# Layer-normalised linear attention followed by a feed-forward layer with routed low-rank experts

A Trainium2 kernel in raw Bass, and a series of changes to it. Each change is traced through the code, then its result is given.

The kernel processes 2048 tokens as sixteen 128-row tiles, then as four groups of 512. Stage 1 normalises and transposes each tile, forms keys, values and low-rank products, accumulates key-value sums, and stores split tokens and stacked low-rank rows (`zt`) to DRAM scratch. A short second stage folds the output projection into per-batch matrices `m_h` and `m_l`. The group loops then compute queries, denominators and attention, and after that the gated feed-forward layer. Every engine runs its own instruction stream, SBUF regions are reused between stages through explicit offsets, and counting semaphores supply all order between engines and transfers.

## The inputs

The reference program's inputs, by name, type and shape:

~~~text
L0_attn_x: float32 [2, 1024, 512]
L0_attn_wq: float32 [512, 512]
L0_attn_bq: float32 [512]
L0_attn_wk: float32 [512, 512]
L0_attn_bk: float32 [512]
L0_attn_wv: float32 [512, 512]
L0_attn_bv: float32 [512]
L0_attn_wo: float32 [512, 512]
L0_attn_bo: float32 [512]
L0_ffn_W_router: float32 [512, 8]
L0_ffn_W_gate: float32 [512, 1376]
L0_ffn_W_up: float32 [512, 1376]
L0_ffn_W_down: float32 [1376, 512]
L0_ffn_sA_gate: float32 [512, 8]
L0_ffn_sB_gate: float32 [8, 1376]
L0_ffn_sA_up: float32 [512, 8]
L0_ffn_sB_up: float32 [8, 1376]
L0_ffn_sA_down: float32 [1376, 8]
L0_ffn_sB_down: float32 [8, 512]
L0_ffn_A_gate: float32 [8, 512, 8]
L0_ffn_B_gate: float32 [8, 8, 1376]
L0_ffn_A_up: float32 [8, 512, 8]
L0_ffn_B_up: float32 [8, 8, 1376]
L0_ffn_A_down: float32 [8, 1376, 8]
L0_ffn_B_down: float32 [8, 8, 512]
L0_ffn_expert_bias: float32 [8]
~~~

## The kernel

This version passes the check below. Parts that the changes do not touch are left out, as marked.

~~~python
import math
from contextlib import ExitStack
import concourse.bass as bass
from concourse import mybir
ALU = mybir.AluOpType
ACT = mybir.ActivationFunctionType
AXX = mybir.AxisListType.X
F32 = mybir.dt.float32
F32R = mybir.dt.float32r
P = 128
BATCH, SEQ, D = 2, 1024, 512
TOK = BATCH * SEQ
KD = D // P
TILES = TOK // P
TB = SEQ // P
GT = 4
GN = GT * P
GROUPS = TOK // GN
GB = GROUPS // BATCH
HEADS, DK = 16, 32
E, R = 8, 8
TOP_K = 2
ER = E * R
DFF = 1376
FC = -(-DFF // P)
NZ = 2 * ER + 2 * R + E
AUG = P + 1
UPW = 2 * KD * P
UPB = 2 * 2 * P
UPC = UPW + UPB
DNC = D + ER + R
SH = ER
SL = ER + R
SH2 = 96
EPS_LN, EPS = 1e-5, 1e-8
RSCALE = 1.0 / R
INPUTS = {
# ... lines 38 to 42 left out
def program(nc, dram, out, scr_hi, scr_lo, scr_z, scr_att):
    ctx = ExitStack()
    with ctx:
        def sem(name):
            return ctx.enter_context(nc.semaphore(name))
        def sb(name, shape, dt=F32):
            return ctx.enter_context(nc.sbuf_tensor(name, shape, dt))
        ident = sb("ident_sb", [P, P])
        wtok = sb("wtok", [P, TILES, E])
        bdn = sb("bdn", [P, 2, D], F32R)
        up_raw = sb("up_raw", [P, FC, UPC])
        dn_raw = sb("dn_raw", [P, FC, DNC])
# ... lines 55 to 59 left out
        base = -(-nc.sbuf_base // 32) * 32
        place = [base]
        def at(name, shape, dt=F32):
            size = 4 * math.prod(shape[1:])
            t = nc.alloc_sbuf_tensor_at(name, shape, dt, offset=place[0])
            place[0] += -(-size // 32) * 32
            assert place[0] <= nc.sbuf_usable_end, (name, place[0])
            return t
        x3_h = at("x3_h", [P, KD, GN], F32R)
        x3_l = at("x3_l", [P, KD, GN], F32R)
        m_h = at("m_h", [P, BATCH, KD, D], F32R)
        wq_at = place[0]
        wq_h = at("wq_h", [P, KD, D], F32R)
        wq_l = at("wq_l", [P, KD, D], F32R)
        qrelu = at("qrelu", [P, GN])
        qexp = at("qexp", [P, 2, GN])
        den = qexp[:, 0, :]
        m_l_at = place[0]
        m_l = at("m_l", [P, BATCH, KD, D], F32R)
        ksel = at("ksel", [P, BATCH, KD, HEADS])
        hrow = at("hrow", [P, KD, P], F32R)
        qf_at = place[0]
        qf = at("qf", [P, KD, GN])
        qn_h = at("qn_h", [P, KD, GN], F32R)
        qn_l = at("qn_l", [P, KD, GN], F32R)
        end_at = place[0]
        kcur = at("kcur", [P, KD, HEADS])
        rr = at("rr", [P, GN], F32R)
        x3r = at("x3r", [P, 2, D])
        place[0] = qf_at
        kvm = at("kvm", [P, KD, P])
        kvt_h = at("kvt_h", [P, KD, P], F32R)
        kvt_l = at("kvt_l", [P, KD, P], F32R)
        wo_h = at("wo_h", [P, KD, D], F32R)
        wo_l = at("wo_l", [P, KD, D], F32R)
        assert place[0] <= end_at - 4 * 4 * P
        place[0] = m_l_at
        w_raw = at("w_raw", [P, 2, KD, D])
        raw_end = place[0]
        place[0] = end_at
        hmask = at("hmask", [P, P])
        hcol = at("hcol", [P, KD, HEADS])
        hrow_raw = at("hrow_raw", [P, KD, P])
        bdn_raw = at("bdn_raw", [P, 2, D])
        place[0] = base
        wk_h = at("wk_h", [P, KD, D], F32R)
        wk_l = at("wk_l", [P, KD, D], F32R)
        wv_h = at("wv_h", [P, KD, D], F32R)
        wv_l = at("wv_l", [P, KD, D], F32R)
        a_h = at("a_h", [P, KD, NZ], F32R)
        a_l = at("a_l", [P, KD, NZ], F32R)
# ... lines 111 to 114 left out
        xn = at("xn", [P, D])
        assert place[0] <= m_l_at
        place[0] = raw_end
        xin = at("xin", [P, 2, D])
        kb = at("kb", [P, D])
# ... lines 120 to 169 left out
        bank = [ctx.enter_context(nc.psum_tensor(f"bank{i}", [P, 512], F32)) for i in range(2)]
        pair = ctx.enter_context(nc.psum_tensor("bank23", [P, 2, 512], F32))
        bank += [pair[:, 0, :], pair[:, 1, :]]
        bank += [ctx.enter_context(nc.psum_tensor(f"bank{i}", [P, 512], F32)) for i in range(4, 8)]
# ... lines 174 to 210 left out
        zt_ready = sem("zt_ready")
        zt_done = sem("zt_done")
        scr_x = [sem("scr_x_even"), sem("scr_x_odd")]
        scr_zd = sem("scr_zd")
        dve1 = sem("dve1")
        act1 = sem("act1")
# ... lines 217 to 220 left out
        kvm_done = sem("kvm_done")
        kvt_ready = sem("kvt_ready")
        kvt_h_done = sem("kvt_h_done")
        kvt_l_done = sem("kvt_l_done")
        m_ready = sem("m_ready")
        m_h_done = sem("m_h_done")
        m_l_done = sem("m_l_done")
        w2_h = sem("w2_h")
        w2_l = sem("w2_l")
        x3_in = sem("x3_in")
        q_ready = sem("q_ready")
        qrelu_done = sem("qrelu_done")
        qmax_done = sem("qmax_done")
        qexp_done = sem("qexp_done")
        q_done = sem("q_done")
        kcur_done = sem("kcur_done")
        den_ready = sem("den_ready")
        rden_done = sem("rden_done")
        rr_h = sem("rr_h")
        rr_done = sem("rr_done")
        exp_ready = sem("exp_ready")
        qn_done = sem("qn_done")
        qnh_done = sem("qnh_done")
        qnl_done = sem("qnl_done")
        att_ready = sem("att_ready")
        x3r_in = [sem("x3r_even"), sem("x3r_odd")]
        xbo_done = sem("xbo_done")
        att_done = sem("att_done")
        att_out = sem("att_out")
        x4_in = sem("x4_in")
        z4_in = sem("z4_in")
# ... lines 252 to 274 left out
        out_done = sem("out_done")
        def wait(eng, s, value):
            if not isinstance(value, int) or value > 0:
                eng.wait_ge(s, value)
        def tiles(eng, body):
            body(0, 0, 0)
            with eng.Fori(0, TILES // 2 - 2) as p:
                body(2 * p + 1, p, 1)
                body(2 * p + 2, p + 1, 0)
            for t in range(TILES - 3, TILES):
                body(t, t // 2, t % 2)
        def ahead(t, n):
            return not isinstance(t, int) or t + n < TILES
        block = ctx.enter_context(nc.Block())
        @block.sync
        def _(sp):
            def load_x(t, s):
                sp.dma_start(xin[:, s, :], dram["x"][bass.ds(t * P, P), :]).then_inc(xin_done[s], 16)
            load_x(0, 0)
            load_x(1, 1)
# ... lines 295 to 298 left out
            def x3_load(g):
                sp.dma_start(x3_h[:].bitcast(F32), scr_hi[:, :, bass.ds(g * GN, GN)]).then_inc(x3_in, 16)
                sp.dma_start(x3_l[:].bitcast(F32), scr_lo[:, :, bass.ds(g * GN, GN)]).then_inc(x3_in, 16)
            def store_z(t):
                sp.wait_ge(zt_done, t + 1)
                sp.dma_start(scr_z[:, :, bass.ds(t * P, P)], zt[:].bitcast(F32)).then_inc(scr_zd, 16)
            def stage1(t, s, more=True):
                if more:
                    sp.wait_ge(ln_done, t + 1)
                    load_x(t + 2, s)
                sp.wait_ge(xtl, t + 1)
                sp.dma_start(scr_hi[:, :, bass.ds(t * P, P)], xt_h[:, s].bitcast(F32)).then_inc(scr_x[s], 16)
                sp.dma_start(scr_lo[:, :, bass.ds(t * P, P)], xt_l[:, s].bitcast(F32)).then_inc(scr_x[s], 16)
            stage1(0, 0)
            for dst, name in ((hmask, "headmask"), (hcol, "headcol"), (hrow_raw, "headrow"), (bdn_raw, "b_dn")):
# ... lines 314 to 326 left out
            stage1(TILES - 1, 1, more=False)
            sp.wait_ge(z_ready, TILES)
            for s in range(2):
                sp.wait_ge(scr_x[s], 32 * TILES // 2)
            x3_load(0)
            store_z(TILES - 2)
            store_z(TILES - 1)
            def x4_load(g):
                for i, src in enumerate((scr_hi, scr_lo)):
                    sp.dma_start(x4[:, bass.ds(g % 2, 1), i].rearrange("p o k n -> p (o k) n").bitcast(F32),
                                 src[:, :, bass.ds(g * GN, GN)]).then_inc(x4_in, 16)
            def x3r_load(t, s):
                sp.dma_start(x3r[:, s, :], dram["x"][bass.ds(t * P, P), :]).then_inc(x3r_in[s], 16)
            def att_store(g, more):
                for j in range(GT):
                    t = g * GT + j
                    sp.wait_ge(att_done, t + 1)
                    sp.dma_start(scr_att[bass.ds(t * P, P), :], x3r[:, j % 2, :]).then_inc(att_out, 16)
                    sp.wait_ge(att_out, 16 * (t + 1))
                    if more or j + 2 < GT:
                        x3r_load(t + 2, j % 2)
# ... lines 348 to 361 left out
            def z4_load(g):
                sp.dma_start(z4[:].bitcast(F32), scr_z[:, :, bass.ds(g * GN, GN)]).then_inc(z4_in, 16)
            def res_load(g):
                sp.dma_start(res[:], scr_att[bass.ds(g * GN, GN), :].rearrange("(j p) n -> p j n", p=P)).then_inc(res_in, 16)
            def store(g):
                for j in range(GT):
                    sp.wait_ge(o_done, g * GT + j + 1)
                    sp.dma_start(out[bass.ds((g * GT + j) * P, P), :], res[:, j, :]).then_inc(out_done, 16)
            z4_load(0)
            res_load(0)
# ... lines 372 to 380 left out
            store(GROUPS - 1)
            sp.wait_ge(out_done, 16 * TILES)
        @block.gpsimd
        def _(pool):
            for dst, name in ((bk_b, "bk"), (bv_b, "bv"), (bo_b, "bo"), (eb_b, "ebias")):
# ... lines 386 to 388 left out
            pool.dma_start(bq_c[:], dram["bq"]).then_inc(consts_in, 16)
            nc.gpsimd.memset(epsln[:], EPS_LN)
            nc.gpsimd.memset(mhalf[:], -0.5).then_inc(pool1, 1)
            pool.wait_ge(pool1, 1)
            def rstd_of(t):
                pool.wait_ge(ln_stats, t + 1)
                nc.gpsimd.tensor_tensor(vare[:], mv[:, 1:2], epsln[:], ALU.add).then_inc(pool1, 1)
                pool.wait_ge(pool1, t + 2)
                nc.gpsimd.tensor_tensor(rstd[:], vare[:], mhalf[:], ALU.pow).then_inc(ln_rstd, 1)
            rstd_of(0)
            with pool.Fori(1, FC + 1) as t:
                rstd_of(t)
                pool.dma_start(up_raw[:, bass.ds(t - 1, 1)], dram["ffn_up"][:, bass.ds(t - 1, 1)]).then_inc(up_in, 16)
                pool.dma_start(dn_raw[:, bass.ds(t - 1, 1)], dram["ffn_dn"][:, bass.ds(t - 1, 1)]).then_inc(dn_in, 16)
            with pool.Fori(FC + 1, TILES) as t:
                rstd_of(t)
            def key_sums(g):
                wait(pool, den_ready, g)
                nc.gpsimd.tensor_copy(kcur[:], ksel[:, bass.ds(g // GB, 1)].rearrange("p o k n -> p (o k) n")
                                      ).then_inc(kcur_done, 1)
            def residual(g):
                for j in range(GT):
                    pool.wait_ge(x3r_in[j % 2], 16 * (2 * g + j // 2 + 1))
                    nc.gpsimd.tensor_tensor(x3r[:, j % 2, :], x3r[:, j % 2, :], bo_b[:], ALU.add).then_inc(xbo_done, 1)
            pool.wait_ge(bdn_done, 1)
            pool.wait_ge(m_l_done, BATCH * KD)
            key_sums(0)
            with pool.Fori(1, GROUPS) as g:
                key_sums(g)
                residual(g - 1)
            residual(GROUPS - 1)
        @block.scalar
        def _(act):
            def round_to(dst, src):
                return nc.scalar.activation(dst, src, ACT.Copy)
            def shared_cols(st):
                return st[:, :, 1, SH:].rearrange("p a (b c) -> p a b c", c=32)[:, :, :, 0:R]
            def tokens_hi(t, s, uses):
                act.wait_ge(xt_ready, t + 1)
                wait(act, scr_x[s], 32 * uses)
                round_to(xt_h[:, s].rearrange("p k n -> p (k n)"), ps_xt[:]).then_inc(xth, 1)
            def lora_out(t):
                act.wait_ge(zt_ready, t + 1)
                act.wait_ge(scr_zd, 16 * (t + 1))
                round_to(zt[:].rearrange("p k n -> p (k n)"), ps_zt[:]).then_inc(zt_done, 1)
            def stage1(t, half, s):
                act.wait_ge(kb_done, t + 1)
                nc.scalar.activation(krelu[:], kb[:], ACT.Relu, scale=-1.0).then_inc(act1, 1)
                act.wait_ge(act1, t + 1)
                wait(act, kf_done, t)
                nc.scalar.activation(kexp[:], krelu[:], ACT.Exp, scale=-1.0).then_inc(kexp_done, 1)
                if ahead(t, 1):
                    tokens_hi(t + 1, 1 - s, half + s)
                act.wait_ge(v_ready, t + 1)
                round_to(vf[:, s, :, 0:P], ps_v[:].rearrange("p (k n) -> p k n", n=P)).then_inc(vf_done, 1)
                act.wait_ge(zraw_done, t + 1)
                nc.scalar.activation(rexp[:], zraw[:, NZ - E:], ACT.Exp, scale=-1.0).then_inc(rexp_done, 1)
                if not (isinstance(t, int) and t == 0):
                    lora_out(t - 1)
                act.wait_ge(zf_done, t + 1)
                round_to(zst[:, :, :, 0:ER], zf[:].unsqueeze(2).to_broadcast([P, 2, 2, ER]))
                round_to(shared_cols(zst), zs[:].unsqueeze(2).to_broadcast([P, 2, 2, R])).then_inc(zhi_done, 1)
            act.sem_inc(scr_zd, 16)
            tokens_hi(0, 0, 0)
            act.wait_ge(wk_in, 16)
            round_to(wk_h[:], w_raw[:, 0]).then_inc(wset_h, 1)
            act.wait_ge(wv_in, 16)
            round_to(wv_h[:], w_raw[:, 1]).then_inc(wset_h, 1)
            act.wait_ge(a_in, 16)
            round_to(a_h[:], a_raw[:]).then_inc(wset_h, 1)
            act.wait_ge(cleared, 1)
            tiles(act, stage1)
            lora_out(TILES - 1)
            act.wait_ge(s2_in, 96)
            act.wait_ge(kv_ready, TILES)
            act.wait_ge(kvm_done, 1)
            round_to(wo_h[:], w_raw[:, 0]).then_inc(w2_h, 1)
            for b in range(BATCH):
                act.wait_ge(kvt_ready, b + 1)
                wait(act, m_ready, b * KD)
                round_to(kvt_h[:].rearrange("p k n -> p (k n)"), ps_zt[:]).then_inc(kvt_h_done, 1)
                if b == 0:
                    round_to(wq_h[:], w_raw[:, 1]).then_inc(w2_h, 1)
                for c in range(KD):
                    act.wait_ge(m_ready, b * KD + c + 1)
                    round_to(m_h[:, b, c], [ps_k, ps_v][c % 2][:]).then_inc(m_h_done, 1)
            round_to(hrow[:], hrow_raw[:]).then_inc(w2_h, 1)
            round_to(bdn[:], bdn_raw[:]).then_inc(w2_h, 1)
            def queries(g):
                for c in range(KD):
                    n = g * KD + c
                    act.wait_ge(q_ready, n + 1)
                    wait(act, qexp_done, n)
                    nc.scalar.activation(qrelu[:], ps_q[c % 2][:], ACT.Relu, scale=-1.0,
                                         bias=nbq[:, c:c + 1]).then_inc(qrelu_done, 1)
                    act.wait_ge(qrelu_done, n + 1)
                    wait(act, q_done, n - 1)
                    nc.scalar.activation(qexp[:, c % 2, :], qrelu[:], ACT.Exp, scale=-1.0).then_inc(qexp_done, 1)
            def normalised(g):
                act.wait_ge(rden_done, g + 1)
                round_to(rr[0:HEADS, :], den[0:HEADS, :]).then_inc(rr_h, 1)
                wait(act, att_ready, g * GT)
                for c in range(KD):
                    act.wait_ge(qn_done, g * KD + c + 1)
                    round_to(qn_h[:, c, :], qf[:, c, :]).then_inc(qnh_done, 1)
            act.wait_ge(m_l_done, BATCH * KD)
            act.wait_ge(rr_clear, 1)
# ... lines 496 to 500 left out
            def split_up(c, s, through):
                act.wait_ge(u_ready, through + 1)
                round_to(up_h[:, s, :], up_raw[:, bass.ds(c, 1), :].rearrange("p o n -> p (o n)")).then_inc(uph_done, 1)
            def split_dn(c, s, through):
                act.wait_ge(d_done, through + 1)
                round_to(dn_h[:, s, :], dn_raw[:, bass.ds(c, 1), :].rearrange("p o n -> p (o n)")).then_inc(dnh_done, 1)
            def chunk(n, c, s, first=False, last=False, before=None):
                if not last:
# ... lines 509 to 515 left out
                act.wait_ge(h_done, n + 2)
                round_to(hid_h[:, s, :], hf[:]).then_inc(hidh_done, 1)
                if last:
                    split_up(0, 0, n + 1)
            def lora_copy(g):
                act.wait_ge(d_done, (g + 1) * FC + 1)
                round_to(zdc[:], ps_zd[0:ER + R, :]).then_inc(zdc_done, 1)
            def stack_hi(g):
                act.wait_ge(zdf_done, g + 1)
                round_to(zdst[:, :, :, 0:ER], zdf[:].unsqueeze(2).to_broadcast([P, GT, 2, ER]))
                round_to(shared_cols(zdst), zds[:].unsqueeze(2).to_broadcast([P, GT, 2, R])).then_inc(zdh_done, 1)
            def stack_out(g):
                act.wait_ge(zdt_ready, g + 1)
                round_to(zdt[:, 0].rearrange("p k n -> p (k n)"), ps_t[:])
                round_to(zdt[:, 1].rearrange("p k n -> p (k n)"), ps_zd[:]).then_inc(zdt_done, 1)
            def group(g, before=None):
                n = g * FC
                if before is not None:
                    lora_copy(before)
                chunk(n, 0, 0, first=True, before=before)
                if before is not None:
                    stack_out(before)
                chunk(n + 1, 1, 1)
                with act.Fori(0, (FC - 3) // 2) as i:
                    chunk(n + 2 * i + 2, 2 * i + 2, 0)
                    chunk(n + 2 * i + 3, 2 * i + 3, 1)
                chunk(n + FC - 1, FC - 1, 0, last=True)
# ... lines 543 to 546 left out
            act.sem_inc(hidh_done, 1)
            act.wait_ge(att_done, TILES)
            nc.scalar.activation(silu[:, 0:1], ident[:, 0:1], ACT.Silu).then_inc(silu_done, 1)
            group(0)
# ... lines 551 to 556 left out
        def _(dve):
            def sub(dst, a, b):
                return nc.vector.tensor_tensor(dst, a, b.bitcast(F32), ALU.subtract)
            steps = {}
            def link(ins, s, base):
                steps[s] = steps.get(s, 0) + 1
                ins.then_inc(s, 1)
                dve.wait_ge(s, base + steps[s])
            def clear():
                nc.vector.memset(kvacc[:], 0.0).then_inc(kvacc_done, 1)
                nc.vector.memset(zst[:].bitcast(F32), 0.0)
                nc.vector.memset(vf[:, :, :, P:AUG], 1.0).then_inc(cleared, 1)
                dve.wait_ge(cleared, 1)
            def stats_of(t, s, uses):
                dve.wait_ge(xin_done[s], 16 * (uses + 1))
                nc.vector.bn_stats(stats[:], xin[:, s, :]).then_inc(bn_done, 1)
                dve.wait_ge(bn_done, t + 1)
                wait(dve, ln_done, t)
                nc.vector.memset(spare[:], 0.0)
                nc.vector.bn_aggr(mv[:], stats[:]).then_inc(ln_stats, 1)
            def normalise(t, s):
                dve.wait_ge(ln_rstd, t + 1)
                wait(dve, xt_ready, t)
                nc.vector.tensor_scalar(xn[:], xin[:, s, :], mv[:, 0:1], rstd[:], ALU.subtract, ALU.mult
                                        ).then_inc(ln_done, 1)
            def tokens_lo(t, s):
                dve.wait_ge(xth, t + 1)
                sub(xt_l[:, s].rearrange("p k n -> p (k n)"), ps_xt[:], xt_h[:, s].rearrange("p k n -> p (k n)")
                    ).then_inc(xtl, 1)
            def key_values(t, pair):
                dve.wait_ge(kv_ready, t + 1)
                acc = kvacc[:, bass.ds(pair // (TB // 2), 1)].rearrange("p o (a b) n -> p (o a) (b n)", b=2)
                nc.vector.tensor_tensor(acc, acc, ps_kv[:, :, 0:2 * AUG], ALU.add).then_inc(kvacc_done, 1)
                dve.wait_ge(kvacc_done, pair + 2)
# ... lines 591 to 611 left out
            def stack_lo(st, zf_, zs_):
                sub(st[:, :, 0, ER:2 * ER], zf_[:], st[:, :, 0, 0:ER])
                return sub(st[:, :, 1, SL:SL + R], zs_[:], st[:, :, 1, SH:SH + R])
            def stage1(t, half, s):
                if ahead(t, 1):
                    normalise(t + 1, 1 - s)
                dve.wait_ge(k_ready, t + 1)
                nc.vector.tensor_tensor(kb[:], ps_k[:], bk_b[:], ALU.add).then_inc(kb_done, 1)
                if ahead(t, 2):
                    stats_of(t + 2, s, half + 1)
                dve.wait_ge(kexp_done, t + 1)
                nc.vector.scalar_tensor_tensor(kf[:, s, :], kb[:], 0.0, kexp[:], ALU.max, ALU.add).then_inc(kf_done, 1)
                if ahead(t, 1):
                    tokens_lo(t + 1, 1 - s)
                dve.wait_ge(z_ready, t + 1)
                nc.vector.tensor_copy(zraw[:], ps_z[:, 0:NZ]).then_inc(zraw_done, 1)
                dve.wait_ge(rexp_done, t + 1)
                dve.wait_ge(zraw_done, t + 1)
                route(t)
                wait(dve, zst_done, t)
                nc.vector.tensor_scalar(zs[:], zraw[:, 2 * ER:2 * ER + 2 * R].rearrange("p (a r) -> p a r", a=2),
                                        RSCALE, None, ALU.mult)
                weight = wtok[:, bass.ds(t, 1), :].unsqueeze(3).to_broadcast([P, 1, E, R])
                for a in range(2):
                    last_z = nc.vector.tensor_tensor(
                        zf[:, a:a + 1].rearrange("p a (e r) -> p a e r", e=E),
                        zraw[:, a * ER:(a + 1) * ER].rearrange("p (a e r) -> p a e r", a=1, e=E), weight, ALU.mult)
                last_z.then_inc(zf_done, 1)
                dve.wait_ge(zhi_done, t + 1)
                stack_lo(zst, zf, zs).then_inc(zst_done, 1)
                if s == 0 and not (isinstance(t, int) and t == 0):
                    key_values(t - 1, half - 1)
# ... lines 644 to 655 left out
            tiles(dve, stage1)
            key_values(TILES - 1, TILES // 2 - 1)
            dve.wait_ge(s2_in, 96)
            nc.vector.tensor_scalar(nbq[:], bq_c[:], -1.0, None, ALU.mult)
            for b in range(BATCH):
                wait(dve, kvt_ready, b)
                for c in range(KD):
                    nc.vector.scalar_tensor_tensor(kvm[:, c, :], bv_b[:, c * P:(c + 1) * P], kvacc[:, b, c, P:AUG],
                                                   kvacc[:, b, c, 0:P], ALU.mult, ALU.add).then_inc(kvb_done, 1)
                dve.wait_ge(kvb_done, (b + 1) * KD)
                nc.vector.tensor_tensor(kvm[:], kvm[:], hmask[:].unsqueeze(1).to_broadcast([P, KD, P]),
                                        ALU.mult).then_inc(kvm_done, 1)
                nc.vector.tensor_tensor(ksel[:, b], hcol[:], kvacc[:, b, :, P:AUG].to_broadcast([P, KD, HEADS]), ALU.mult)
                if b == 0:
                    dve.wait_ge(w2_h, 1)
                    dve.wait_ge(zt_done, TILES)
                    sub(wo_l[:], w_raw[:, 0], wo_h[:]).then_inc(w2_l, 1)
                dve.wait_ge(kvt_h_done, b + 1)
                sub(kvt_l[:].rearrange("p k n -> p (k n)"), ps_zt[:], kvt_h[:].rearrange("p k n -> p (k n)")
                    ).then_inc(kvt_l_done, 1)
                for c in range(KD):
                    dve.wait_ge(m_h_done, b * KD + c + 1)
                    if b == 0 and c == 0:
                        dve.wait_ge(w2_h, 2)
                        sub(wq_l[:], w_raw[:, 1], wq_h[:]).then_inc(w2_l, 1)
                        dve.wait_ge(w2_l, 2)
                    sub(m_l[:, b, c], [ps_k, ps_v][c % 2][:], m_h[:, b, c]).then_inc(m_l_done, 1)
            dve.wait_ge(w2_h, 4)
            for r0, r1 in ((0, ER), (SH2, P)):
                last = sub(bdn[r0:r1, 1], bdn_raw[r0:r1, 1], bdn[r0:r1, 1])
            last.then_inc(bdn_done, 1)
            def queries(g):
                for c in range(KD):
                    n = g * KD + c
                    dve.wait_ge(qrelu_done, n + 1)
                    nc.vector.tensor_scalar(qf[:, c, :], ps_q[c % 2][:], bq_c[:, c:c + 1], 0.0, ALU.add, ALU.max
                                            ).then_inc(qmax_done, 1)
                    dve.wait_ge(qmax_done, n + 1)
                    dve.wait_ge(qexp_done, n + 1)
                    nc.vector.tensor_tensor(qf[:, c, :], qf[:, c, :], qexp[:, c % 2, :], ALU.add).then_inc(q_done, 1)
            def attention(g, js):
                for j in js:
                    t = g * GT + j
                    dve.wait_ge(att_ready, t + 1)
                    dve.wait_ge(xbo_done, t + 1)
                    nc.vector.tensor_tensor(x3r[:, j % 2, :], x3r[:, j % 2, :], ps_att[j % 2][:], ALU.add
                                            ).then_inc(att_done, 1)
            def group(g, first=False):
                queries(g)
                if not first:
                    attention(g - 1, (0, 1))
                dve.wait_ge(den_ready, g + 1)
                nc.vector.tensor_scalar(den[0:HEADS, :], ps_den[0:HEADS, :], EPS, None, ALU.add).then_inc(dene_done, 1)
                dve.wait_ge(dene_done, g + 1)
                nc.vector.reciprocal(den[0:HEADS, :], den[0:HEADS, :]).then_inc(rden_done, 1)
                dve.wait_ge(rden_done, g + 1)
                dve.wait_ge(rr_h, g + 1)
                sub(rr[DK:DK + HEADS, :], den[0:HEADS, :], rr[0:HEADS, :]).then_inc(rr_done, 1)
                if not first:
                    attention(g - 1, (2, 3))
                def scaled(c):
                    dve.wait_ge(exp_ready, g * KD + c + 1)
                    nc.vector.tensor_tensor(qf[:, c, :], qf[:, c, :], ps_exp[c % 2][:], ALU.mult).then_inc(qn_done, 1)
                scaled(0)
                for c in range(KD):
                    if c + 1 < KD:
                        scaled(c + 1)
                    dve.wait_ge(qn_done, g * KD + c + 1)
                    dve.wait_ge(qnh_done, g * KD + c + 1)
                    sub(qn_l[:, c, :], qf[:, c, :], qn_h[:, c, :]).then_inc(qnl_done, 1)
            dve.wait_ge(bdn_done, 1)
            dve.wait_ge(scr_zd, 16 * (TILES + 1))
            nc.vector.memset(rr[:].bitcast(F32), 0.0).then_inc(rr_clear, 1)
            dve.wait_ge(rr_clear, 1)
            group(0, first=True)
            with dve.Fori(1, GROUPS) as g:
                group(g)
            dve.sem_inc(h_done, 1)
            dve.sem_inc(hidl_done, 1)
            def split_up(c, s, nth):
                raw = up_raw[:, bass.ds(c, 1), :].rearrange("p o n -> p (o n)")
                dve.wait_ge(uph_done, nth)
                sub(up_l[:, s, :], raw[:, 0:UPW], up_h[:, s, 0:UPW])
                for r0, r1 in ((0, ER), (SH2, P)):
                    rows = up_h[r0:r1, s, UPW:].rearrange("p (a b n) -> p a b n", a=2, b=2)[:, :, 1]
                    last = sub(rows, raw[r0:r1, UPW:].rearrange("p (a b n) -> p a b n", a=2, b=2)[:, :, 1], rows)
                last.then_inc(upl_done, 1)
            def split_dn(c, s, nth):
                dve.wait_ge(dnh_done, nth)
                sub(dn_l[:, s, :], dn_raw[:, bass.ds(c, 1), :].rearrange("p o n -> p (o n)"), dn_h[:, s, :]
                    ).then_inc(dnl_done, 1)
            def chunk(n, c, s, last=False, due=None):
# ... lines 748 to 761 left out
            def lora_rows(g):
                dve.wait_ge(zdr_ready, g + 1)
                zd = ps_t[:, 0:GT * (ER + R)].rearrange("p (j n) -> p j n", j=GT)
                nc.vector.tensor_scalar(zds[:], zd[:, :, ER:], RSCALE, None, ALU.mult)
                nc.vector.tensor_tensor(zdf[:].rearrange("p j (e r) -> p j e r", e=E),
                                        zd[:, :, 0:ER].rearrange("p j (e r) -> p j e r", e=E),
                                        wtok[:, bass.ds(g * GT, GT), :].unsqueeze(3).to_broadcast([P, GT, E, R]),
                                        ALU.mult).then_inc(zdf_done, 1)
                dve.wait_ge(zdf_done, g + 1)
                dve.wait_ge(zdh_done, g + 1)
                stack_lo(zdst, zdf, zds).then_inc(zdst_done, 1)
            def results(g):
                dve.wait_ge(res_in, 16 * (g + 1))
                for j in range(GT):
                    dve.wait_ge(o_ready, g * GT + j + 1)
                    nc.vector.tensor_tensor(res[:, j, :], res[:, j, :], ps_out[j][:], ALU.add).then_inc(o_done, 1)
            def late_group(g, before=None):
                n = g * FC
                chunk(n, 0, 0, due=None if before is None else lambda: lora_rows(before))
                if before is None:
                    dve.wait_ge(att_out, 16 * TILES)
                    nc.vector.memset(zdst[:].bitcast(F32), 0.0).then_inc(late_clear, 1)
                    dve.wait_ge(late_clear, 1)
# ... lines 785 to 792 left out
            attention(GROUPS - 1, range(GT))
            dve.wait_ge(att_done, TILES)
            late_group(0)
            with dve.Fori(1, GROUPS) as g:
# ... lines 797 to 800 left out
        def _(pe):
            def product(dst, lhs, rhs, start, stop, **kw):
                (lh, ll), (rh, rl) = lhs, rhs
                nc.tensor.matmul(dst, lh, rh, start=start, stop=False, **kw)
                nc.tensor.matmul(dst, lh, rl, start=False, stop=False, **kw)
                return nc.tensor.matmul(dst, ll, rh, start=False, stop=stop, **kw)
            def tile_of(dst, s, wh, wl):
                for k in range(KD):
                    last = product(dst, (xt_h[:, s, k, :], xt_l[:, s, k, :]), (wh[:, k, :], wl[:, k, :]),
                                   k == 0, k == KD - 1)
                return last
            def transpose_tokens(t):
                pe.wait_ge(ln_done, t + 1)
                wait(pe, xtl, t)
                for k in range(KD):
                    last = nc.tensor.transpose(ps_xt[:, k * P:(k + 1) * P], xn[:, k * P:(k + 1) * P], ident[:])
                last.then_inc(xt_ready, 1)
# ... lines 818 to 831 left out
            def stage1(t, half, s):
                first = isinstance(t, int) and t == 0
                pe.wait_ge(xtl, t + 1)
                wait(pe, kb_done, t)
                if first:
                    pe.wait_ge(wset_l, 1)
                tile_of(ps_k[:], s, wk_h, wk_l).then_inc(k_ready, 1)
                if ahead(t, 1):
                    transpose_tokens(t + 1)
                wait(pe, vf_done, t)
                if first:
                    pe.wait_ge(wset_l, 2)
                tile_of(ps_v[:], s, wv_h, wv_l).then_inc(v_ready, 1)
                wait(pe, zraw_done, t)
                if first:
                    pe.wait_ge(wset_l, 3)
                tile_of(ps_z[:, 0:NZ], s, a_h, a_l).then_inc(z_ready, 1)
                if not first:
                    finish(t - 1, half - 1 + s, 1 - s)
# ... lines 851 to 856 left out
            for b in range(BATCH):
                pe.wait_ge(kvm_done, b + 1)
                wait(pe, kvt_l_done, b)
                if b == 0:
                    pe.wait_ge(zt_done, TILES)
                for c in range(KD):
                    last = nc.tensor.transpose(ps_zt[:, c * P:(c + 1) * P], kvm[:, c, :], ident[:])
# ... lines 864 to 866 left out
                for c in range(KD):
                    wait(pe, m_l_done, b * KD + c - 1)
                    product([ps_k, ps_v][c % 2][:], (kvt_h[:, c, :], kvt_l[:, c, :]), (wo_h[:, c, :], wo_l[:, c, :]),
                            True, True).then_inc(m_ready, 1)
            def queries(g):
                pe.wait_ge(x3_in, 32 * (g + 1))
                for c in range(KD):
                    wait(pe, qmax_done, g * KD + c - 1)
                    for k in range(KD):
                        cols = slice(c * P, (c + 1) * P)
                        last = product(ps_q[c % 2][:], (wq_h[:, k, cols], wq_l[:, k, cols]), (x3_h[:, k, :], x3_l[:, k, :]),
                                       k == 0, k == KD - 1)
                    last.then_inc(q_ready, 1)
            def denominators(g):
                pe.wait_ge(kcur_done, g + 1)
                pe.wait_ge(q_done, (g + 1) * KD)
                wait(pe, rden_done, g)
                for c in range(KD):
                    last = nc.tensor.matmul(ps_den[0:HEADS, :], kcur[:, c, :], qf[:, c, :], start=(c == 0), stop=(c == KD - 1))
                last.then_inc(den_ready, 1)
            def expand(g):
                pe.wait_ge(rr_done, g + 1)
                for c in range(KD):
                    wait(pe, qn_done, g * KD + c - 1)
                    nc.tensor.matmul(ps_exp[c % 2][:], hrow[:, c, :], rr[:], start=True, stop=True).then_inc(exp_ready, 1)
            def attention(g, js):
                pe.wait_ge(qnl_done, (g + 1) * KD)
                for j in js:
                    t = g * GT + j
                    if j >= 2:
                        pe.wait_ge(att_done, t - 1)
                    for c in range(KD):
                        rhs = [m[:, bass.ds(g // GB, 1), c, :].rearrange("p o n -> p (o n)") for m in (m_h, m_l)]
                        cols = slice(j * P, (j + 1) * P)
                        last = product(ps_att[j % 2][:], (qn_h[:, c, cols], qn_l[:, c, cols]), rhs, c == 0, c == KD - 1)
                    last.then_inc(att_ready, 1)
            pe.wait_ge(w2_l, 2)
            pe.wait_ge(m_l_done, BATCH * KD)
            queries(0)
            denominators(0)
            pe.wait_ge(w2_h, 3)
            expand(0)
            with pe.Fori(1, GROUPS) as g:
                queries(g)
                attention(g - 1, (0, 1))
                denominators(g)
                attention(g - 1, (2, 3))
                expand(g)
            attention(GROUPS - 1, range(GT))
            def gate_or_up(g, n, s, a, first=False):
                dst, free, ready = ((ps_g, silu_done, g_ready), (ps_u, h_done, u_ready))[a]
                pe.wait_ge(upl_done, n + 1)
                if first:
                    pe.wait_ge(x4_in, 32 * (g + 1))
                pe.wait_ge(free, n + 1)
                for k in range(KD):
                    cols = slice((a * KD + k) * P, (a * KD + k + 1) * P)
                    rhs = [x4[:, bass.ds(g % 2, 1), i, k, :].rearrange("p o n -> p (o n)") for i in range(2)]
                    product(dst[:], (up_h[:, s, cols], up_l[:, s, cols]), rhs, k == 0, False)
                if first:
# ... lines 927 to 932 left out
            def gate_up(g, n, s):
                gate_or_up(g, n, s, 0)
                gate_or_up(g, n, s, 1)
            def down(g, n, s, first=False, last=False):
                pe.wait_ge(dnl_done, n + 1)
                pe.wait_ge(hidl_done, n + 2)
                if first:
                    wait(pe, o_done, g * GT)
                for j in range(GT):
                    cols = slice(j * P, (j + 1) * P)
# ... lines 943 to 949 left out
            def lora_rows(g):
                pe.wait_ge(zdc_done, g + 1)
                for j in range(GT):
                    last = nc.tensor.transpose(ps_t[:, j * (ER + R):(j + 1) * (ER + R)], zdc[:, j * P:(j + 1) * P],
                                               ident[0:ER + R, 0:ER + R])
                last.then_inc(zdr_ready, 1)
            def lora_stack(g):
                pe.wait_ge(zdst_done, g + 1)
                for b, dst in enumerate((ps_t, ps_zd)):
                    for j in range(GT):
                        last = nc.tensor.transpose(dst[:, j * P:(j + 1) * P], zdst[:, j, b, :].bitcast(F32), ident[:])
                last.then_inc(zdt_ready, 1)
            def lora_add(g):
                pe.wait_ge(zdt_done, g + 1)
                for j in range(GT):
                    for b in range(2):
                        last = nc.tensor.matmul(ps_out[j][:], zdt[:, b, j, :], bdn[:, b, :], start=False, stop=(b == 1),
                                                skip_group_check=True)
                    last.then_inc(o_ready, 1)
            def group(g, before=None):
                n = g * FC
                gate_or_up(g, n, 0, 0, first=True)
                if before is None:
                    pe.wait_ge(att_done, TILES)
                else:
                    lora_rows(before)
                gate_or_up(g, n, 0, 1)
                if before is not None:
                    lora_stack(before)
                gate_or_up(g, n + 1, 1, 0)
                if before is not None:
                    lora_add(before)
                gate_or_up(g, n + 1, 1, 1)
                down(g, n, 0, first=True)
                with pe.Fori(0, (FC - 3) // 2) as i:
                    gate_up(g, n + 2 * i + 2, 0)
                    down(g, n + 2 * i + 1, 1)
                    gate_up(g, n + 2 * i + 3, 1)
                    down(g, n + 2 * i + 2, 0)
                gate_up(g, n + FC - 1, 0)
                down(g, n + FC - 2, 1)
                down(g, n + FC - 1, 0, last=True)
# ... lines 992 to 997 left out
def kernel(**inputs):
# ... lines 999 to 1004 left out
    def chunked(w):
        return np.ascontiguousarray(w.reshape(-1, P, w.shape[1]).transpose(1, 0, 2))
    def padded(w, rows, cols):
        full = np.zeros((rows, cols), f32)
        full[:w.shape[0], :w.shape[1]] = w
        return full
    def experts_in(a):
        return a.transpose(1, 0, 2).reshape(a.shape[1], ER)
    def experts_out(b):
        return b.reshape(ER, b.shape[2])
    def blocks(b, shared):
        full = np.zeros((P, 2, b.shape[1]), f32)
        full[0:ER, 0] = full[ER:2 * ER, 0] = full[0:ER, 1] = b
        full[SH:SH + R, 1] = full[SL:SL + R, 1] = full[SH2:SH2 + R, 1] = shared
        return full
# ... lines 1020 to 1051 left out
    for name, shape in INPUTS.items():
        feeds[f"in_{name}"] = np.ascontiguousarray(arrays[name])
        assert feeds[f"in_{name}"].shape == shape
        dram[name] = nc.dram_tensor(f"in_{name}", shape, F32, kind="ExternalInput").ap()
    out = nc.dram_tensor("out_0", (TOK, D), F32, kind="ExternalOutput").ap()
    scr_hi = nc.dram_tensor("scr_hi", (P, KD, TOK), F32, kind="Internal").ap()
    scr_lo = nc.dram_tensor("scr_lo", (P, KD, TOK), F32, kind="Internal").ap()
    scr_z = nc.dram_tensor("scr_z", (P, 4, TOK), F32, kind="Internal").ap()
    scr_att = nc.dram_tensor("scr_att", (TOK, D), F32, kind="Internal").ap()
# ... lines 1061 to 1064 left out
~~~

## The check

Each version is built for the chip and then run in the instruction-level simulator with its race detector on. The run must end, and the outputs must be finite and agree with the reference within bounds. A version can fail by a data race (a PSUM bank conflict among them), a semaphore race, a deadlock, NaN or inf, wrong values, a read of memory that it has not written, or a refusal by the build. The simulator fills memory that was never written with NaN and refuses most reads of bytes that still belong to an earlier tile.

## Change 1, to the kernel above

~~~diff
--- before.py
+++ after.py
@@ -429,7 +429,7 @@
                 round_to(xt_h[:, s].rearrange("p k n -> p (k n)"), ps_xt[:]).then_inc(xth, 1)
             def lora_out(t):
                 act.wait_ge(zt_ready, t + 1)
-                act.wait_ge(scr_zd, 16 * (t + 1))
+                wait(act, scr_zd, 16 * t)
                 round_to(zt[:].rearrange("p k n -> p (k n)"), ps_zt[:]).then_inc(zt_done, 1)
             def stage1(t, half, s):
                 act.wait_ge(kb_done, t + 1)
@@ -448,7 +448,6 @@
                 act.wait_ge(zf_done, t + 1)
                 round_to(zst[:, :, :, 0:ER], zf[:].unsqueeze(2).to_broadcast([P, 2, 2, ER]))
                 round_to(shared_cols(zst), zs[:].unsqueeze(2).to_broadcast([P, 2, 2, R])).then_inc(zhi_done, 1)
-            act.sem_inc(scr_zd, 16)
             tokens_hi(0, 0, 0)
             act.wait_ge(wk_in, 16)
             round_to(wk_h[:], w_raw[:, 0]).then_inc(wset_h, 1)
@@ -668,7 +667,6 @@
                 nc.vector.tensor_tensor(ksel[:, b], hcol[:], kvacc[:, b, :, P:AUG].to_broadcast([P, KD, HEADS]), ALU.mult)
                 if b == 0:
                     dve.wait_ge(w2_h, 1)
-                    dve.wait_ge(zt_done, TILES)
                     sub(wo_l[:], w_raw[:, 0], wo_h[:]).then_inc(w2_l, 1)
                 dve.wait_ge(kvt_h_done, b + 1)
                 sub(kvt_l[:].rearrange("p k n -> p (k n)"), ps_zt[:], kvt_h[:].rearrange("p k n -> p (k n)")
@@ -724,7 +722,7 @@
                     dve.wait_ge(qnh_done, g * KD + c + 1)
                     sub(qn_l[:, c, :], qf[:, c, :], qn_h[:, c, :]).then_inc(qnl_done, 1)
             dve.wait_ge(bdn_done, 1)
-            dve.wait_ge(scr_zd, 16 * (TILES + 1))
+            dve.wait_ge(scr_zd, 16 * TILES)
             nc.vector.memset(rr[:].bitcast(F32), 0.0).then_inc(rr_clear, 1)
             dve.wait_ge(rr_clear, 1)
             group(0, first=True)
~~~

The change drops the initial `act.sem_inc(scr_zd, 16)`, lowers the waits on `scr_zd` in `lora_out` and before the `rr` memset by 16, and removes the vector engine's `zt_done` wait before `wo_l`. Two things are to be checked: whether each `lora_out` write of `zt` follows the previous `store_z` transfer's completion, and whether `w2_h` alone orders earlier users of `wo_l`'s bytes before its write.

`scr_zd` now starts at 0, and each `store_z` adds 16 when its transfer is complete. `lora_out(t)` waits through `wait(act, scr_zd, 16 * t)`, and `store_z(t)` waits for `zt_done` at `t + 1`, which only that write supplies. One store is therefore outstanding at a time, and 16t means t whole stores, so store t - 1 has read `zt` before write t. Tile 0 has no predecessor. The bound before the `rr` memset, 16 × 16 = 256, is all sixteen stores.

`wo_l` is written behind `dve.wait_ge(w2_h, 1)`. The first `w2_h` increment rides on the rounding into `wo_h`, which the scalar engine issues after `lora_out(TILES - 1)`. That call has passed `zt_ready` at 16 and carries the sixteenth `zt_done`.

The Trainium skill (PSUM — Partial Sum Buffer) gives ScalarE a strict FIFO queue and increments that fire on completion. `w2_h` at 1 therefore includes `zt_done` at 16, and the removed wait ordered nothing more.

Verdict: it passes the check.

Result: the version passed the check.

## Change 2, to the kernel above

~~~diff
--- before.py
+++ after.py
@@ -904,7 +904,7 @@
             pe.wait_ge(m_l_done, BATCH * KD)
             queries(0)
             denominators(0)
-            pe.wait_ge(w2_h, 3)
+            pe.wait_ge(w2_h, 4)
             expand(0)
             with pe.Fori(1, GROUPS) as g:
                 queries(g)
~~~

The change raises the tensor engine's wait on `w2_h` before `expand(0)` from 3 to 4. Two things are to be checked: whether `w2_h` reaches 4 without any step that itself depends on `expand(0)`, and whether the rounded `hrow` is complete before the first matmul in `expand(0)` reads it.

`w2_h` receives four increments, all from the scalar engine: the roundings into `wo_h`, `wq_h`, `hrow` and `bdn`. No wait stands between the third and the fourth. The second-stage waits ahead of them are `s2_in`, `kv_ready`, `kvm_done`, `kvt_ready` and `m_ready` up to 8. The tensor engine issues the `kvm` transposes and the eight `m_ready` products before `queries(0)`, and it has already waited for `m_l_done` at 8. The vector engine first waits on `exp_ready` inside `group(0)`, after all its `kvm_done` and `m_l_done` increments. The count of 4 therefore arrives with no help from `expand(0)`.

`expand(0)` reads `hrow[:, c, :]` and `rr`. Exactly four increments exist, so a count of 4 needs every one of them, the one attached to the `hrow` rounding included. That rounding is complete when the first matmul issues. `rr` keeps its own line, `pe.wait_ge(rr_done, g + 1)`. The semaphore never falls, so later trips of the loop need no further wait.

Verdict: it passes the check.

Result: the version passed the check.

## Change 3, on top of change 1

~~~diff
--- before.py
+++ after.py
@@ -448,6 +448,7 @@
                 act.wait_ge(zf_done, t + 1)
                 round_to(zst[:, :, :, 0:ER], zf[:].unsqueeze(2).to_broadcast([P, 2, 2, ER]))
                 round_to(shared_cols(zst), zs[:].unsqueeze(2).to_broadcast([P, 2, 2, R])).then_inc(zhi_done, 1)
+            act.sem_inc(scr_zd, 16)
             tokens_hi(0, 0, 0)
             act.wait_ge(wk_in, 16)
             round_to(wk_h[:], w_raw[:, 0]).then_inc(wset_h, 1)
@@ -667,6 +668,7 @@
                 nc.vector.tensor_tensor(ksel[:, b], hcol[:], kvacc[:, b, :, P:AUG].to_broadcast([P, KD, HEADS]), ALU.mult)
                 if b == 0:
                     dve.wait_ge(w2_h, 1)
+                    dve.wait_ge(zt_done, TILES)
                     sub(wo_l[:], w_raw[:, 0], wo_h[:]).then_inc(w2_l, 1)
                 dve.wait_ge(kvt_h_done, b + 1)
                 sub(kvt_l[:].rearrange("p k n -> p (k n)"), ps_zt[:], kvt_h[:].rearrange("p k n -> p (k n)")
~~~

The change restores `act.sem_inc(scr_zd, 16)` and the vector engine's `zt_done` wait before `wo_l`, leaving the waits `16 * t` in `lora_out` and `16 * TILES` before the `rr` memset. Two things are to be checked: whether `16 * t` on `scr_zd` means that `store_z(t - 1)` has finished reading `zt`, and whether `16 * TILES` means that all `TILES` stores have finished.

`act.sem_inc(scr_zd, 16)` puts 16 on the semaphore before any store, and each `store_z` adds 16 when its transfer is complete. After n stores the count is 16(n + 1). `lora_out(t)` waits for only `16 * t`, which t - 1 stores supply, namely stores 0 to t - 2. `lora_out(1)`, for example, needs 16, which is there from the start.

`store_z(t - 1)` begins once `zt_done` is t and reads the single `zt` buffer. The other wait in `lora_out`, on `zt_ready`, announces `ps_zt` and says nothing of that transfer. The waits in `lora_out` thus leave the scalar engine's write of tile t into `zt` unordered against the DMA still reading tile t - 1, and where no other wait orders the two, `scr_z` can receive the wrong tile's columns.

Before the `rr` memset, `16 * TILES` = 256 is 16 plus fifteen stores, so `store_z(TILES - 1)` is not covered. This second fault lies behind all of stage 1, and the write of `zt` is met first. The restored `zt_done` wait counts writes of `zt`, not their stores.

Verdict: it fails with a data race.

Result: the version failed with a data race.

~~~text
RaceCondition: Single-core race (core 0)
WRITE(zt_115) without proper synchronization with prior op READ(zt_115) that updates scr_zd to 224, but this WRITE only waited on scr_zd >= 208. The prior op is SDMA packets on HWDGE queue of SP (qSPDynamicHW) engines 0,1,2,3,4,5,6,7,8,9,10,11,12,13,14,15 (#66 on engine 0).
Prior Instruction I-214 :  SP DMACopy wait:S[zt_done]>=13 out=[dt.float32@scr_z_set+1536:[[2048, 512], [1, 1], [1, 128]]] in=[dt.float32@zt_115_set:[[512, 128], [128, 4], [1, 128]]] queue=qSPDynamicHW mode=Copy oob_is_err=True cce_op=AluOpType.bypass single_packet=False ant_dge_precooked=False  update:S[scr_zd]+=16
[cut]
~~~
